# A change to a kernel

A Trainium2 kernel in raw Bass. Each change is traced through the code before it is run; then its result is given, and at the end why.

## The inputs

From the reference program:

~~~python
kernel_name = 'mk_early_fusion_d2_tok_img256_r4_7f3a3f'
~~~

The reference program's inputs, by name, type and shape:

~~~text
x: float32 [128, 1, 84, 84]
txt: float32 [128, 32, 64]
L0_tok_W: float32 [7, 64]
L0_tok_b: float32 [64]
L0_attn_c: float32 [1, 64, 64]
L0_ffn_router_w: float32 [8, 64]
L0_ffn_w1: float32 [8, 64, 64]
L0_ffn_b1: float32 [8, 64]
L0_ffn_w2: float32 [8, 64, 64]
L0_ffn_b2: float32 [8, 64]
L1_attn_Wq: float32 [64, 512]
L1_attn_Wk: float32 [64, 512]
L1_attn_Wv: float32 [64, 512]
L1_attn_Wo: float32 [512, 64]
L1_ffn_W1: float32 [64, 256]
L1_ffn_b1: float32 [256]
L1_ffn_Wg: float32 [256, 8]
L1_ffn_bg: float32 [8]
L1_ffn_Wd: float32 [8, 256, 64]
L1_ffn_bd: float32 [8, 64]
~~~

## The kernel

This version passes the check below. Parts that the changes do not touch are left out, as marked.

~~~python
import numpy as np
from contextlib import ExitStack
import concourse.bass as bass
from concourse import mybir
F32 = mybir.dt.float32
F32R = mybir.dt.float32r
ALU = mybir.AluOpType
ACT = mybir.ActivationFunctionType
AX_X = mybir.AxisListType.X
B = 128
IMG = 84
G8 = 8
T = 96
TI = G8 * G8
D = 64
NMAP = 7
NE = 8
HEADS = 8
GB = 4
GT = GB * T
NG = B // GB
CH = NE * D // 128
# ... lines 23 to 28 stand in the diff
BIAS_HIGH, BIAS_LOW = 64, 96
NEVER = -2.0 ** 100
def halves(ap, n):
    return ap.rearrange("p (b x) -> p b x", b=n)
def backwards(ap):
    *outer, (step, n) = [list(d) for d in ap.ap]
    return bass.AP(tensor=ap.tensor, offset=ap.offset + (n - 1) * step, ap=[*outer, [-step, n]])
def expert_outer(ap):
    return ap.rearrange("p (e c) -> p e c", e=NE)
def expert_inner(ap):
    return ap.rearrange("p (c e) -> p e c", e=NE)
def over(ap, n):
    return ap.unsqueeze(2).to_broadcast([ap.shape[0], ap.shape[1], n])
class Norm:
    def __init__(self, sb, sem, tag, nb):
        def two(name, cols):
# ... lines 45 to 83 left out
        self.high = sem(f"{tag}_high")
        self.low = sem(f"{tag}_low")
        self.turned = sem(f"{tag}_turned")
        self.stored = sem(f"{tag}_stored")
# ... lines 88 to 95 left out
def split_turn(nc, pe, S, ident, ps, t, q, first, n):
    for b in range(n):
        last = nc.tensor.transpose(ps[:, b * T:(b + 1) * T],
# ... lines 99 to 101 left out
def front(nc, sb, pb, sem, A, P):
    CB = 16
    NC = B // CB
    R = 4 * G8
    MAPS = NMAP * G8
    with ExitStack() as tmp:
        def scratch(name, shape, dt=F32):
            return tmp.enter_context(nc.sbuf_tensor(name, shape, dt))
        x = scratch("image", [IMG, B * IMG])
        rows = scratch("row_filters", [IMG, R])
        cols = scratch("col_filters", [IMG, 4 * MAPS])
# ... lines 113 to 120 left out
        gate2 = scratch("gate2_raw", [128, HC * NE])
        down2 = scratch("down2_raw", [128, HC * NE * D])
        bias_row, bias_turned, bias_low = (scratch(n, [BIAS_HIGH + 1, NE * D])[BIAS_HIGH:BIAS_HIGH + 1, :]
                                           for n in ("bd_raw", "bd_turned", "bd_low"))
        ones = scratch("ones_raw", [128, 128])
        zeros = scratch("zeros_raw", [128, 512])
# ... lines 127 to 133 stand in the diff
        cleared = sem("projection_cleared")
        bias_cleared = sem("biases_cleared")
        pick_cleared = sem("pick_cleared")
        projection = sem("projection_loaded")
# ... lines 138 to 143 left out
        stored = P["tokens_stored"]
        arrived, text = P["tokens_arrived"], P["text_arrived"]
        taps_loaded = sem("taps_loaded")
        loaded = sem("weights_loaded")
# ... lines 148 to 150 left out
        split = sem("weights_split")
        bias_split = sem("down_bias_split")
# ... lines 153 to 155 left out
        for s in range(2):
            at = slice(s * D, (s + 1) * D)
            loads += [(up[at, :].rearrange("p (e f) -> p e f", e=NE), w1),
                      (router[at, :], A["L0_ffn_router_w"].rearrange("e d -> d e")),
                      (wq[at, :], A["L1_attn_Wq"]), (wk[at, :], A["L1_attn_Wk"]), (wv[at, :], A["L1_attn_Wv"]),
                      (up2[at, :], A["L1_ffn_W1"])]
        loads += [(wo[:, :], A["L1_attn_Wo"].rearrange("(u h) c -> u (h c)", h=HEADS)),
                  (P["down"][:, :].rearrange("p (k c) -> p k c", k=CH),
                   A["L0_ffn_w2"].rearrange("(k two) f c -> (two f) k c", two=2)),
                  (P["up_bias"][:, :], A["L0_ffn_b1"].rearrange("(k two) f -> (two f) k", two=2)),
# ... lines 166 to 172 stand in the diff
        for k in range(HC):
            loads.append((down2[:, k * NE * D:(k + 1) * NE * D].rearrange("p (e c) -> p e c", e=NE),
                          A["L1_ffn_Wd"][:, k * 128:(k + 1) * 128, :].rearrange("e p c -> p e c")))
        n_loads = len(loads) * 16
        with nc.Block() as block:
            @block.sync
            def _(sp):
                sp.dma_start(rows[:, :], A["c_rows"]).then_inc(filters, 16)
                for k in range(NC):
                    sp.dma_start(x[:, k * CB * IMG:(k + 1) * CB * IMG].rearrange("p (b c) -> p b c", b=CB),
                                 A["x"][k * CB:(k + 1) * CB, 0].rearrange("b r c -> r b c")).then_inc(images[k], 16)
                    if k == 0:
                        sp.dma_start(cols[:, :], A["c_cols"]).then_inc(filters, 16)
# ... lines 186 to 188 left out
                for k in range(NC):
                    sp.wait_ge(evacuated, k + 1)
                    sp.dma_start(P["tok_dram"][k * CB:(k + 1) * CB].rearrange("b (i j) d -> (b i) (j d)", j=G8),
                                 tok[k % 4][:, :]).then_inc(stored[k % 4], 16)
                    if k in (1, 3):
                        for i in (k - 1, k):
                            sp.wait_ge(stored[i % 4], 16 * (i // 4 + 1))
                        n = 2 * CB
                        b0 = (k - 1) * CB
                        sp.dma_start(halves(P["h"][0:TI, b0 * D:(b0 + n) * D], n),
# ... lines 199 to 202 left out
            def _(pool):
                nc.gpsimd.memset(ones[:, :], 1.0).then_inc(zeroed, 1)
                nc.gpsimd.memset(zeros[:, :], 0.0).then_inc(zeroed, 1)
                nc.gpsimd.memset(cpad[:, :], 0.0).then_inc(zeroed, 1)
# ... lines 207 to 213 stand in the diff
                pool.wait_ge(cleared, 2)
                for j in range(G8):
                    pool.dma_start(proj[j:j + (NMAP - 1) * G8 + 1:G8, j * D:(j + 1) * D],
                                   A["L0_tok_W"]).then_inc(projection, 16)
                    pool.dma_start(proj[MAPS:MAPS + 1, j * D:(j + 1) * D],
                                   A["L0_tok_b"].unsqueeze(0)).then_inc(projection, 16)
# ... lines 220 to 241 stand in the diff
                    pe.wait_ge(images[k], 16)
                    if k >= 4:
                        pe.wait_ge(copied, k - 3)
                    for b in range(CB):
                        at = (k * CB + b) * IMG
                        last = nc.tensor.matmul(ps[k % 4][0:IMG, b * R:(b + 1) * R], x[:, at:at + IMG],
                                                rows[:, :], start=True, stop=True)
                    last.then_inc(filtered, 1)
                def column_filters(n):
                    pe.wait_ge(copied, 4 * n + 4)
                    for r in range(4):
                        last = nc.tensor.matmul(ps[4 + n][0:MAPS, :], cols[:, r * MAPS:(r + 1) * MAPS],
# ... lines 254 to 272 left out
                for i in range(4, NC):
                    project(i)
            @block.scalar
# ... lines 276 to 282 stand in the diff
                    act.wait_ge(projected, k + 1)
                    if k >= 4:
                        act.wait_ge(stored[k % 4], 16 * (k // 4))
                    nc.scalar.activation(tok[k % 4][:, :], ps[6 + k % 2][:, :], ACT.Copy).then_inc(evacuated, 1)
            @block.vector
            def _(dve):
# ... lines 289 to 301 left out
                dve.wait_ge(loaded, n_loads)
                count = [0]
                def done(ins):
                    count[0] += 1
                    ins.then_inc(split, 1)
                def both(high, low, src):
                    done(nc.vector.tensor_copy(high, src))
                    dve.wait_ge(split, count[0])
                    done(nc.vector.tensor_tensor(low, src, high.bitcast(F32), ALU.subtract))
                both(P["up_high"][:, :], P["up_low"][:, :], up[:, :])
# ... lines 312 to 325 stand in the diff
def convolution(nc, sb, pb, sem, A, P):
    QC = 4
    with ExitStack() as tmp:
        def scratch(name, shape, dt=F32):
            return tmp.enter_context(nc.sbuf_tensor(name, shape, dt))
# ... lines 331 to 334 left out
        stored, arrived = P["tokens_stored"], P["tokens_arrived"]
        wt = sem("weights_turned")
        wc = sem("weights_copied")
# ... lines 338 to 352 left out
        with nc.Block() as block:
# ... lines 354 to 374 left out
            def _(dve):
# ... lines 376 to 393 left out
                for n in range(D // QC):
                    dve.wait_ge(convolved, n + 1)
                    at = hv[:, n * QC:(n + 1) * QC, :]
# ... lines 397 to 452 left out
    step(nc.vector.tensor_reduce(largest, probs, axis=AX_X, op=ALU.max))
    step(nc.vector.tensor_tensor(ties, probs, over(largest, NE), ALU.is_equal))
    step(nc.vector.tensor_tensor(ties, ties, rank.unsqueeze(1).to_broadcast([p, n, NE]), ALU.mult))
    step(nc.vector.tensor_reduce(top, ties, axis=AX_X, op=ALU.max))
    step(nc.vector.tensor_tensor(out, ties, over(top, NE), ALU.is_equal))
def route(nc, sb, pb, sem, A, P):
    RB = 8
# ... lines 460 to 462 left out
    with ExitStack() as kept, ExitStack() as tmp:
        logits = kept.enter_context(nc.sbuf_tensor("logits", [T, B * NE], F32))
        def scratch(name, shape, dt=F32):
            return tmp.enter_context(nc.sbuf_tensor(name, shape, dt))
# ... lines 467 to 470 left out
        ps_turn = [pb(f"route_turn{i}", [128, 512]) for i in range(4)]
        ps_logit = [pb(f"route_logit{i}", [128, 512]) for i in range(2)]
        scored = sem("router_scored")
# ... lines 474 to 565 left out
        PER = 8
# ... lines 567 to 570 left out
        v3 = lambda t: t[:, :].rearrange("p (b e) -> p b e", e=NE)
# ... lines 572 to 640 left out
def nth_of_parity(g, q):
    return Half(g + (2 - q))
def within(edge, shift, low=0):
    return edge is None or low <= edge - shift < NG
def at_least(edge, shift, low):
    return edge is None or edge - shift >= low
def experts(nc, sb, pb, sem, A, P):
    with ExitStack() as tmp:
        def scratch(name, shape, dt=F32):
            return tmp.enter_context(nc.sbuf_tensor(name, shape, dt))
        L = Norm(scratch, sem, "ln3", GB)
        S = Split(scratch, sem, "ln3", GB)
        hidden = scratch("hidden", [128, CH * GT])
# ... lines 654 to 656 left out
        ps_up = [pb(f"ex_up{i}", [128, 512]) for i in range(2)]
# ... lines 658 to 660 left out
        upped = sem("ex_upped")
# ... lines 662 to 664 left out
        activated = sem("ex_activated")
        gated_ready = sem("ex_gated")
        downed = sem("ex_downed")
# ... lines 668 to 675 left out
        cols = lambda t, c: t[:, c * GT:(c + 1) * GT]
        RUN = (0, NG + 4, 6, NG - 1)
# ... lines 678 to 682 left out
                def body(g, q, edge):
                    if not within(edge, 0):
                        return
                    if at_least(edge, 0, 2):
                        sp.wait_ge(biased, g - 1)
                    sp.dma_start(gate[q][0:2 * NE, :].bitcast(F32).rearrange("r (b t) -> r b t", t=T),
                                 gates[:, q * GB:(q + 1) * GB, bass.ds((g - q) * (T // 2), T)]
                                 ).then_inc(gate_loaded[q], 16)
# ... lines 691 to 694 left out
                def down(g, q, c, edge):
                    pe.wait_ge(gated_ready, g * CH + (c + 1))
                    if c == 0:
                        if at_least(edge, 1, 1):
                            pe.wait_ge(copied, g)
                        for s in range(2):
                            rhs = gate[q][:, :].bitcast(F32).rearrange("p (m s t) -> p m s t", s=2, t=T)[:, :, s, :]
                            last = nc.tensor.matmul(ps_down[s * D:(s + 1) * D, 0:GT // 2], P["down_bias"][:, :], rhs,
                                                    start=True, stop=False)
                        last.then_inc(biased, 1)
                    for s in range(2):
                        rhs = cols(gated, c).rearrange("p (m s t) -> p m s t", s=2, t=T)[:, :, s, :]
                        last = nc.tensor.matmul(ps_down[s * D:(s + 1) * D, 0:GT // 2],
                                                P["down"][:, c * D:(c + 1) * D], rhs, start=False, stop=(c == CH - 1))
                    last.then_inc(downed, 1)
# ... lines 710 to 819 left out
                def body(g, q, edge):
                    if within(edge, 3):
                        norm_rstd(nc, pool, L, P["norm_consts"], g - 3, 1 - q)
                run_bodies(pool, body, *RUN)
def attention(nc, sb, pb, sem, A, P):
    with ExitStack() as tmp:
        def scratch(name, shape, dt=F32):
            return tmp.enter_context(nc.sbuf_tensor(name, shape, dt))
# ... lines 828 to 842 left out
        high = sem("at_xm_high")
        low = sem("at_xm_low")
        scored = sem("at_scored")
# ... lines 846 to 856 left out
        RUN = (-1, NG + 3, 5, NG - 2)
# ... lines 858 to 860 left out
        with nc.Block() as block:
            @block.sync
            def _(sp):
                def body(g, q, edge):
                    if within(edge, 4):
                        sp.wait_ge(updated, g - 3)
                        sp.dma_start(P["h_dram"][bass.ds((g - 4) * GB, GB)].rearrange("b t d -> t b d"),
                                     h_at(g - 4)).then_inc(h_stored, 16)
                    if not within(edge, 0):
                        return
                    if at_least(edge, 0, 2):
                        sp.wait_ge(scored, g * GB - GB)
                        sp.wait_ge(applied, g * GB - GB)
                    sp.dma_start(x[q][1][:, :].bitcast(F32),
                                 P["xs"][:, bass.ds(g * GT, GT)].bitcast(F32)).then_inc(staged[q], 16)
                    for half in range(2):
                        sp.dma_start(x[q][0][half * D:(half + 1) * D, :].bitcast(F32),
                                     P["xs"][(1 - half) * D:(2 - half) * D, bass.ds(g * GT, GT)].bitcast(F32)
                                     ).then_inc(staged[q], 16)
                    sp.dma_start(xt[q][:, :], P["xn"][:, bass.ds(g * GB * D, GB * D)]).then_inc(staged[q], 16)
# ... lines 881 to 883 left out
            def _(pe):
# ... lines 885 to 916 left out
                def body(g, q, edge):
                    for b in range(GB):
# ... lines 919 to 946 left out
                        if b == 3 and within(edge, 1):
                            pe.wait_ge(copied, g)
                            for m in range(GB // 2):
                                last = nc.tensor.transpose(ps_misc[0:T, m * 128:(m + 1) * 128],
# ... lines 951 to 954 left out
            def _(act):
                def body(g, q, edge):
# ... lines 957 to 984 left out
            def _(dve):
# ... lines 986 to 994 left out
                def body(g, q, edge):
                    ahead, main, mid, tail, last = (within(edge, s) for s in (-1, 0, 1, 2, 3))
# ... lines 997 to 1027 left out
                    if mid:
                        dve.wait_ge(turned_back, g)
                        nc.vector.scalar_tensor_tensor(
                            out=h_at(g - 1), in0=ps_misc[0:T, 0:GB * D].rearrange("p (b x) -> p b x", b=GB),
                            scalar=0.0, in1=h_at(g - 1), op0=ALU.max, op1=ALU.add).then_inc(updated, 1)
                run_bodies(dve, body, *RUN)
            @block.gpsimd
            def _(pool):
                def body(g, q, edge):
                    if within(edge, 2):
                        norm_rstd(nc, pool, L, P["norm_consts"], g - 2, q)
                run_bodies(pool, body, *RUN)
def last_layer(nc, sb, pb, sem, A, P):
    with ExitStack() as tmp:
        def scratch(name, shape, dt=F32):
            return tmp.enter_context(nc.sbuf_tensor(name, shape, dt))
# ... lines 1044 to 1054 stand in the diff
        total = scratch("exp_total", [128, NT])
        share = [scratch(f"probability{i}", [128, NT]) for i in range(2)]
# ... lines 1057 to 1075 stand in the diff
        less_ready = sem("la_less_ready")
        warped = sem("la_warped")
        share_step = sem("la_share_step")
        scaled = sem("la_scaled")
        finished = sem("la_finished")
        loaded = [sem(f"la_residual_loaded{i}") for i in range(2)]
        stored = [sem(f"la_stored{i}") for i in range(2)]
        by_tile = lambda t: t.rearrange("b t d -> (b t) d").rearrange("(n p) d -> p n d", p=128)
# ... lines 1084 to 1095 stand in the diff
                def body(g, q, edge):
                    if within(edge, 0):
# ... lines 1098 to 1132 stand in the diff
                def up(g, edge):
# ... lines 1134 to 1231 stand in the diff
                def rest(g, q, c):
# ... lines 1233 to 1263 stand in the diff
                                            ALU.add).then_inc(share_step, 1)
                    dve.wait_ge(share_step, g * SHARE + 1)
                    nc.vector.reciprocal(inverse[:, :], inverse[:, :]).then_inc(share_step, 1)
                    dve.wait_ge(share_step, g * SHARE + 2)
                    nc.vector.tensor_reduce(total[:, :], v3(inverse), axis=AX_X, op=ALU.add).then_inc(share_step, 1)
                    dve.wait_ge(share_step, g * SHARE + 3)
                    nc.vector.tensor_scalar(total[:, :], total[:, :], 2.0, float(-NE), ALU.mult,
                                            ALU.add).then_inc(share_step, 1)
                    dve.wait_ge(share_step, g * SHARE + 4)
                    if at_least(edge, 0, 2):
# ... lines 1274 to 1288 stand in the diff
    gates_dram = nc.dram_tensor("gates_dram", (8 * 2 * NE, B // 8 * T), F32, kind="Internal").ap()
    h_dram = nc.dram_tensor("h_dram", (B, T, D), F32, kind="Internal").ap()
    cpad_dram = nc.dram_tensor("cpad_dram", (D, 2 * T), F32, kind="Internal").ap()
    with ExitStack() as ctx:
        def sb(name, shape, dt=F32):
            return ctx.enter_context(nc.sbuf_tensor(name, shape, dt))
        def sem(name):
            return ctx.enter_context(nc.semaphore(name))
        P = dict(
            h=sb("h", [T, B * D]),
            up_high=sb("up_high", [128, NE * D], F32R), up_low=sb("up_low", [128, NE * D], F32R),
            router=sb("router", [128, 2 * NE], F32R),
            down=sb("down", [128, CH * D]), up_bias=sb("up_bias", [128, CH]), down_bias=sb("down_bias", [128, D]),
            sel=sb("sel", [128, CH * 128], F32R),
            score_high=sb("score_high", [128, HEADS * D], F32R), score_low=sb("score_low", [128, HEADS * D], F32R),
# ... lines 1304 to 1312 stand in the diff
            tokens_arrived=[sem(f"tokens_arrived{i}") for i in range(4)], text_arrived=sem("text_arrived"),
            tok_dram=tok_dram, cpad_dram=cpad_dram, gates=gates_dram, h_dram=h_dram)
        def phase(fn):
            with ExitStack() as banks:
                fn(nc, sb, lambda name, shape: banks.enter_context(nc.psum_tensor(name, shape, F32)), sem, A, P)
# ... lines 1318 to 1331 left out
def _resize(n):
    scale = n / G8
# ... lines 1334 to 1336 left out
def _constants():
# ... lines 1338 to 1346 left out
    rows = np.concatenate([f.T for f in filt], 1)
    maps = [(0, 0), (1, 0), (0, 1), (1, 1), (3, 2), (2, 3), (3, 3)]
    cols = np.zeros((IMG, 4, NMAP, G8))
    for m, (r, c) in enumerate(maps):
        cols[:, r, m, :] = filt[c].T
# ... lines 1352 to 1365 stand in the diff
def kernel(**inputs):
    import concourse.bacc as bacc
    from concourse.bass_utils import run_bass_kernel_spmd
    nc = bacc.Bacc("TRN2", target_bir_lowering=False, num_devices=1)
    arrays, A = {}, {}
    for name, a in [(n, inputs[n]) for n in _INS] + list(_constants().items()):
        a = np.ascontiguousarray(a)
        arrays[f"in_{name}"] = a
        A[name] = nc.dram_tensor(f"in_{name}", a.shape, mybir.dt.from_np(a.dtype), kind="ExternalInput").ap()
    A["out"] = nc.dram_tensor("out_0", (B, T, D), F32, kind="ExternalOutput").ap()
# ... lines 1376 to 1378 left out
~~~

## The check

Each version is built for the chip and then run in the instruction-level simulator with its race detector on. The run must end, and the outputs must be finite and agree with the reference within bounds. A version can fail by a data race, a semaphore race, a deadlock, NaN or inf, wrong values, a read of memory that it has not written, or a refusal by the build. The simulator fills memory that was never written with NaN and refuses most reads of bytes that still belong to an earlier tile.

## Change 1, to the kernel above

~~~diff
--- before.py
+++ after.py
@@ -23,6 +23,7 @@
 HID = 256
 HC = HID // 128
 NT = GT // 128
+WIDE = NE * D + NE
 LB = 16
 NLG = B // LB
 EPS = 1e-5
@@ -127,7 +128,7 @@
         taps = scratch("taps", [D, D])
         cpad = scratch("cpad", [D, 2 * T])
         sel_raw = scratch("sel_raw", [2 * NE, CH * 128])
-        pick_raw = scratch("pick_raw", [2 * NE * NT, NT * NE])
+        pick_raw = scratch("pick_raw", [2 * NE, NE])
         ps = [pb(f"front_ps{i}", [128, 512]) for i in range(8)]
         filters = sem("filters_loaded")
         images = [sem(f"image_loaded{k}") for k in range(NC)]
@@ -166,7 +167,7 @@
                   (P["down_bias"][0:NE, :], A["L0_ffn_b2"]), (P["down_bias"][NE:2 * NE, :], A["L0_ffn_b2"]),
                   (P["up2_bias"][:, :], A["L1_ffn_b1"].rearrange("(k p) -> p k", p=128)),
                   (gate2[:, :].rearrange("p (k e) -> p k e", k=HC), A["L1_ffn_Wg"].rearrange("(k p) e -> p k e", p=128)),
-                  (P["gate2_bias"][0:NE, :], A["L1_ffn_bg"].unsqueeze(1)),
+                  (P["gate2_bias"][:, :], A["L1_ffn_bg"].unsqueeze(0).to_broadcast([128, NE])),
                   (bias_row[:, :].rearrange("a (e c) -> a e c", e=NE), A["L1_ffn_bd"].unsqueeze(0)),
                   (P["ident"][:, :], A["c_ident"]), (P["rank"][:, :], A["c_rank"]),
                   (sel_raw[:, :], A["c_sel"]), (pick_raw[:, :], A["c_pick"])]
@@ -207,7 +208,6 @@
                 nc.gpsimd.memset(P["norm_consts"][0][:, :], -0.5)
                 nc.gpsimd.memset(P["norm_consts"][1][:, :], D * EPS)
                 nc.gpsimd.memset(P["down_bias"][:, :], 0.0).then_inc(bias_cleared, 1)
-                nc.gpsimd.memset(P["gate2_bias"][:, :], 0.0).then_inc(bias_cleared, 1)
                 nc.gpsimd.memset(proj[:, :], 0.0).then_inc(cleared, 1)
                 nc.gpsimd.memset(maps[:, :], 1.0).then_inc(cleared, 1)
                 nc.gpsimd.memset(P["pick"][:, :].bitcast(F32), 0.0).then_inc(pick_cleared, 1)
@@ -220,22 +220,18 @@
                 pool.wait_ge(projection, 2 * G8 * 16)
                 pool.wait_ge(loaded, n_loads)
                 pool.wait_ge(pick_cleared, 1)
-                nc.gpsimd.tensor_copy(
-                    P["pick"][0:2 * NE * NT, :].rearrange("p (n c e) -> p n c e", n=NT, e=NE),
-                    pick_raw[:, :].rearrange("p (n e) -> p n e", n=NT).unsqueeze(2).to_broadcast(
-                        [2 * NE * NT, NT, D, NE]))
-                each = [1, NT, NE * D]
-                of_tiles = lambda row: P["pick"][row:row + 1, :].rearrange("p (n x) -> p n x", n=NT)
+                nc.gpsimd.tensor_copy(P["pick"][0:2 * NE, :].rearrange("p (c e) -> p c e", e=NE),
+                                      pick_raw[:, :].unsqueeze(1).to_broadcast([2 * NE, D, NE]))
+                nc.gpsimd.tensor_copy(P["ident_rounded"][:, :], P["ident"][:, :])
                 nc.gpsimd.tensor_copy(expert_inner(bias_turned[:, :]), expert_outer(bias_row[:, :])).then_inc(bias_split, 1)
                 pool.wait_ge(bias_split, 1)
-                nc.gpsimd.tensor_copy(of_tiles(BIAS_HIGH), bias_turned[:, :].unsqueeze(1).to_broadcast(each)
-                                      ).then_inc(bias_split, 1)
+                nc.gpsimd.tensor_copy(P["pick"][BIAS_HIGH:BIAS_HIGH + 1, :], bias_turned[:, :]).then_inc(bias_split, 1)
                 pool.wait_ge(bias_split, 2)
                 nc.gpsimd.tensor_tensor(bias_low[:, :], bias_turned[:, :],
-                                        P["pick"][BIAS_HIGH:BIAS_HIGH + 1, 0:NE * D].bitcast(F32),
+                                        P["pick"][BIAS_HIGH:BIAS_HIGH + 1, :].bitcast(F32),
                                         ALU.subtract).then_inc(bias_split, 1)
                 pool.wait_ge(bias_split, 3)
-                nc.gpsimd.tensor_copy(of_tiles(BIAS_LOW), bias_low[:, :].unsqueeze(1).to_broadcast(each))
+                nc.gpsimd.tensor_copy(P["pick"][BIAS_LOW:BIAS_LOW + 1, :], bias_low[:, :])
             @block.tensor
             def _(pe):
                 def row_filters(k):
@@ -276,7 +272,7 @@
             def _(act):
                 with nc.allow_non_contiguous_dma(reason="a few small transposed weights"):
                     act.dma_start(taps[:, :], A["L0_attn_c"][0]).then_inc(taps_loaded, 16)
-                    act.wait_ge(bias_cleared, 2)
+                    act.wait_ge(bias_cleared, 1)
                     for dst, src in loads:
                         act.dma_start(dst, src).then_inc(loaded, 16)
                 for k in range(NC):
@@ -312,14 +308,10 @@
                 both(P["router"][:, 0:NE], P["router"][:, NE:2 * NE], router[:, :])
                 both(P["up2_high"][:, :], P["up2_low"][:, :], up2[:, :])
                 for k in range(HC):
-                    at = slice(k * NE * D, (k + 1) * NE * D)
+                    at, gate_at = slice(k * WIDE, k * WIDE + NE * D), slice(k * WIDE + NE * D, (k + 1) * WIDE)
                     both(expert_inner(P["down2_high"][:, at]), expert_inner(P["down2_low"][:, at]),
-                         expert_outer(down2[:, at]))
-                done(nc.vector.tensor_copy(P["gate2"][:, :], zeros[:, 0:HC * 128]))
-                dve.wait_ge(split, count[0])
-                for k in range(HC):
-                    both(P["gate2"][:, k * 128:k * 128 + NE], P["gate2"][:, k * 128 + NE:k * 128 + 2 * NE],
-                         gate2[:, k * NE:(k + 1) * NE])
+                         expert_outer(down2[:, k * NE * D:(k + 1) * NE * D]))
+                    both(P["down2_high"][:, gate_at], P["down2_low"][:, gate_at], gate2[:, k * NE:(k + 1) * NE])
                 done(nc.vector.tensor_copy(P["sel"][:, :], zeros[:, :]))
                 dve.wait_ge(split, count[0])
                 done(nc.vector.tensor_copy(P["sel"][0:2 * NE, :], sel_raw[:, :]))
@@ -1044,11 +1036,10 @@
         hidden = scratch("hidden2", [128, HC * GT])
         hh = [scratch(f"hidden_high{i}", [128, HC * GT], F32R) for i in range(2)]
         hl = [scratch(f"hidden_low{i}", [128, HC * GT], F32R) for i in range(2)]
-        lt = scratch("logits_turned", [128, GT])
         small = scratch("logits_now", [128, NT * NE])
         largest = scratch("largest_logit", [128, NT])
-        marks = scratch("marks", [128, 128])
-        marks_turned = [scratch(f"marks_turned{i}", [128, 128], F32R) for i in range(2)]
+        marks = [scratch(f"marks{i}", [128, 128], F32R) for i in range(NT)]
+        marks_turned = [scratch(f"marks_turned{i}", [128, 128], F32R) for i in range(NT)]
         less = [scratch(f"logits_less_max{i}", [128, NT * NE]) for i in range(2)]
         warp = scratch("logit_tanh", [128, NT * NE])
         inverse = scratch("inverse", [128, NT * NE])
@@ -1057,19 +1048,16 @@
         y = [scratch(f"chosen_output{i}", [128, NT * D]) for i in range(2)]
         hs = [scratch(f"residual{i}", [128, NT * D]) for i in range(2)]
         ps_up = [pb(f"la_up{i}", [128, 512]) for i in range(HC)]
-        ps_logit = pb("la_logit", [128, 512])
-        ps_turn = pb("la_turn", [128, 512])
-        ps_y = [pb(f"la_y{i}", [128, 512]) for i in range(NT)]
+        ps_y = [pb(f"la_y{i}", [128, 1024]) for i in range(NT)]
         upped = sem("la_upped")
         activated = sem("la_activated")
         high = sem("la_high")
         low = sem("la_low")
         scored = sem("la_scored")
-        logit_copied = sem("la_logit_copied")
-        logit_turned = sem("la_logit_turned")
         choice_step = sem("la_choice_step")
+        marks_cleared = sem("la_marks_cleared")
         marked = sem("la_marked")
-        marks_cleared = sem("la_marks_cleared")
+        marks_ready = sem("la_marks_turned")
         marks_copied = sem("la_marks_copied")
         downed = sem("la_downed")
         picked = sem("la_picked")
@@ -1084,12 +1072,11 @@
         h_tiles, out_tiles = by_tile(P["h_dram"]), by_tile(A["out"])
         tiles = lambda t: t[:, :].rearrange("p (n d) -> p n d", d=D)
         cols = lambda t, c: t[:, c * GT:(c + 1) * GT]
-        of_marks = marks[:, 0:2 * NE * NT].rearrange("p (n s e) -> p n s e", s=2, e=NE)
         v3 = lambda t: t[:, :].rearrange("p (n e) -> p n e", e=NE)
-        CHOICE = 4
-        MARKS = NT * 128
+        turned_at = lambda t: ps_up[t % 2][:, GT:GT + 128]
+        CHOICE = 2
         SHARE = 5
-        RUN = (-1, NG, 3, NG - 2)
+        RUN = (-1, NG + 1, 3, NG - 2)
         with nc.Block() as block:
             @block.sync
             def _(sp):
@@ -1098,35 +1085,47 @@
                         if at_least(edge, 0, 2):
                             sp.wait_ge(finished, g - 1)
                         sp.dma_start(tiles(hs[q]), h_tiles[:, bass.ds(g * NT, NT), :]).then_inc(loaded[q], 16)
-                    if within(edge, 1):
-                        sp.wait_ge(finished, g)
-                        sp.dma_start(out_tiles[:, bass.ds((g - 1) * NT, NT), :], tiles(y[1 - q])
-                                     ).then_inc(stored[1 - q], 16)
+                    if within(edge, 2):
+                        sp.wait_ge(finished, g - 1)
+                        sp.dma_start(out_tiles[:, bass.ds((g - 2) * NT, NT), :], tiles(y[q])).then_inc(stored[q], 16)
                 run_bodies(sp, body, *RUN)
                 for s in stored:
                     sp.wait_ge(s, 16 * (NG // 2))
             @block.gpsimd
             def _(pool):
-                nc.gpsimd.memset(marks[:, :], 0.0).then_inc(marks_cleared, 1)
-                pool.wait_ge(marks_cleared, 1)
-                for row in (BIAS_HIGH, BIAS_LOW):
-                    nc.gpsimd.memset(marks[:, row:row + 1], 1.0).then_inc(marks_cleared, 1)
+                for t in marks:
+                    nc.gpsimd.memset(t[:, :].bitcast(F32), 0.0).then_inc(marks_cleared, 1)
+                pool.wait_ge(marks_cleared, NT)
+                for t in marks:
+                    for row in (BIAS_HIGH, BIAS_LOW):
+                        nc.gpsimd.memset(t[:, row:row + 1].bitcast(F32), 1.0).then_inc(marks_cleared, 1)
+                pool.wait_ge(marks_cleared, 3 * NT)
+                def mark(g, t, edge):
+                    n = g * NT + t
+                    pool.wait_ge(choice_step, (n + 1) * CHOICE)
+                    if at_least(edge, 0, 1):
+                        pool.wait_ge(marks_ready, n - 2)
+                    for i, op in enumerate((ALU.is_lt, ALU.is_ge)):
+                        nc.gpsimd.tensor_tensor(marks[t][:, i * NE:(i + 1) * NE], small[:, t * NE:(t + 1) * NE],
+                                                largest[:, t:t + 1].to_broadcast([128, NE]), op).then_inc(marked, 1)
                 def body(g, q, edge):
                     if within(edge, 1):
-                        pool.wait_ge(share_step, g * SHARE)
-                        pool.wait_ge(picked, g * NT)
-                        nc.gpsimd.tensor_tensor(tiles(y[1 - q]), tiles(y[1 - q]), over(share[1 - q][:, :], D),
+                        mark(g - 1, 2, None if edge is None else edge - 1)
+                        if at_least(edge, 1, 2):
+                            pool.wait_ge(warped, g - 2)
+                        nc.gpsimd.tensor_tensor(v3(less[1 - q]), v3(small), over(largest[:, :], NE),
+                                                ALU.subtract).then_inc(less_ready, 1)
+                    if within(edge, 2):
+                        pool.wait_ge(share_step, (g - 1) * SHARE)
+                        pool.wait_ge(picked, (g - 1) * NT)
+                        nc.gpsimd.tensor_tensor(tiles(y[q]), tiles(y[q]), over(share[q][:, :], D),
                                                 ALU.mult).then_inc(scaled, 1)
-                        pool.wait_ge(loaded[1 - q], nth_of_parity(g - 1, 1 - q) * 16)
-                        pool.wait_ge(scaled, g)
-                        nc.gpsimd.tensor_tensor(y[1 - q][:, :], y[1 - q][:, :], hs[1 - q][:, :],
-                                                ALU.add).then_inc(finished, 1)
+                        pool.wait_ge(loaded[q], nth_of_parity(g - 2, q) * 16)
+                        pool.wait_ge(scaled, g - 1)
+                        nc.gpsimd.tensor_tensor(y[q][:, :], y[q][:, :], hs[q][:, :], ALU.add).then_inc(finished, 1)
                     if within(edge, 0):
-                        pool.wait_ge(choice_step, g * CHOICE + 2)
-                        if at_least(edge, 0, 2):
-                            pool.wait_ge(warped, g - 1)
-                        nc.gpsimd.tensor_tensor(v3(less[q]), v3(small), over(largest[:, :], NE),
-                                                ALU.subtract).then_inc(less_ready, 1)
+                        mark(g, 0, edge)
+                        mark(g, 1, edge)
                 run_bodies(pool, body, *RUN)
             @block.tensor
             def _(pe):
@@ -1134,98 +1133,109 @@
                     for c in range(HC):
                         if at_least(edge, -1, 1):
                             pe.wait_ge(activated, g * HC + (c + 1))
+                        if c == 0 and at_least(edge, 0, 1):
+                            pe.wait_ge(marks_copied, g * NT - 1)
                         x = P["xs"][:, bass.ds((g + 1) * GT, GT)]
                         nc.tensor.matmul(ps_up[c][:, 0:GT], P["up2_high"][:, c * 128:(c + 1) * 128], x,
                                          start=True, stop=False)
                         nc.tensor.matmul(ps_up[c][:, 0:GT], P["up2_low"][:, c * 128:(c + 1) * 128], x,
                                          start=False, stop=True).then_inc(upped, 1)
-                def turn(g, edge):
-                    pe.wait_ge(logit_copied, g + 1)
-                    if at_least(edge, 0, 1):
-                        pe.wait_ge(choice_step, (g - 1) * CHOICE + 1)
-                        pe.wait_ge(marks_copied, g)
-                    for t in range(NT):
-                        last = nc.tensor.transpose(ps_turn[:, t * 128:(t + 1) * 128],
-                                                   lt[:, t * 128:(t + 1) * 128], P["ident"][:, :])
-                    last.then_inc(logit_turned, 1)
-                def down(g, q, t, edge):
-                    if t == 0:
-                        pe.wait_ge(low, (g + 1) * HC)
-                    if at_least(edge, 0, 1):
-                        pe.wait_ge(picked, (g - 1) * NT + (t + 1))
-                    out = ps_y[t][:, :]
-                    tb = lambda c: slice(c * GT + t * 128, c * GT + (t + 1) * 128)
-                    wc = lambda c: slice(c * 512, (c + 1) * 512)
-                    for c in range(HC):
-                        nc.tensor.matmul(out, hh[q][:, tb(c)], P["down2_high"][:, wc(c)], start=(c == 0), stop=False)
-                        nc.tensor.matmul(out, hh[q][:, tb(c)], P["down2_low"][:, wc(c)], start=False, stop=False)
-                        nc.tensor.matmul(out, hl[q][:, tb(c)], P["down2_high"][:, wc(c)], start=False, stop=False)
-                def mark(g):
-                    pe.wait_ge(choice_step, (g + 1) * CHOICE)
-                    nc.tensor.transpose(ps_turn[:, MARKS:MARKS + 128], marks[:, :], P["ident"][:, :]).then_inc(marked, 1)
-                def bias_and_pick(g, q, t):
-                    if t == 0:
-                        pe.wait_ge(marks_copied, g + 1)
-                    nc.tensor.matmul(ps_y[t][:, :], marks_turned[q][:, :], P["pick"][:, t * 512:(t + 1) * 512],
-                                     start=False, stop=True).then_inc(downed, 1)
-                def logits(g, q, edge):
-                    pe.wait_ge(low, (g + 2) * HC)
-                    if at_least(edge, -1, 1):
-                        pe.wait_ge(logit_copied, g + 1)
-                    for c in range(HC):
-                        for h in (hh, hl):
-                            last = nc.tensor.matmul(ps_logit[:, 0:GT], P["gate2"][:, c * 128:(c + 1) * 128],
-                                                    cols(h[1 - q], c), start=(c == 0 and h is hh),
-                                                    stop=(c == HC - 1 and h is hl))
-                    last.then_inc(scored, 1)
-                def body(g, q, edge):
+                def down(g, q, t, edge, third):
+                    if third == 0:
+                        if t == 0:
+                            pe.wait_ge(low, (g + 1) * HC)
+                        if at_least(edge, 0, 1):
+                            pe.wait_ge(picked, g * NT + t - 2)
+                    for i in (2 * third, 2 * third + 1):
+                        c, factor = i // 3, i % 3
+                        tokens = slice(c * GT + t * 128, c * GT + (t + 1) * 128)
+                        h = hl if factor == 2 else hh
+                        w = P["down2_low"] if factor == 1 else P["down2_high"]
+                        for a, b in ((0, 256), (256, WIDE)):
+                            last = nc.tensor.matmul(ps_y[t][:, 2 * a:2 * a + b - a], h[q][:, tokens],
+                                                    w[:, c * WIDE + a:c * WIDE + b], start=(i == 0), stop=False,
+                                                    skip_group_check=True)
+                    if third == 2:
+                        last.then_inc(scored, 1)
+                def turn_marks(g, t, edge, up_to):
+                    n = g * NT + t
+                    pe.wait_ge(marked, (n + 1) * 2)
+                    pe.wait_ge(activated, up_to)
+                    if at_least(edge, 0, 1) or t:
+                        pe.wait_ge(marks_copied, n)
+                    nc.tensor.matmul(turned_at(t), marks[t][:, :], P["ident_rounded"][:, :], start=True,
+                                     stop=True).then_inc(marks_ready, 1)
+                def bias_and_pick(g, t):
+                    pe.wait_ge(marks_copied, g * NT + (t + 1))
+                    for a in (0, 256):
+                        last = nc.tensor.matmul(ps_y[t][:, 2 * a:2 * a + 256], marks_turned[t][:, :],
+                                                P["pick"][:, a:a + 256], start=False, stop=True, skip_group_check=True)
+                    last.then_inc(downed, 1)
+                def body(g, q, edge):
+                    main, mid = within(edge, 0), within(edge, 1)
+                    before = None if edge is None else edge - 1
+                    up_to = (g + 2) * HC if within(edge, -1) else NG * HC
                     if within(edge, -1):
                         up(g, edge)
-                    if within(edge, 0):
-                        turn(g, edge)
-                        down(g, q, 0, edge)
-                        mark(g)
-                        down(g, q, 1, edge)
-                        bias_and_pick(g, q, 0)
-                        bias_and_pick(g, q, 1)
-                        down(g, q, 2, edge)
-                        bias_and_pick(g, q, 2)
-                    if within(edge, -1):
-                        logits(g, q, edge)
+                    if main:
+                        down(g, q, 0, edge, 0)
+                    if mid:
+                        bias_and_pick(g - 1, 1)
+                    if main:
+                        down(g, q, 0, edge, 1)
+                    if mid:
+                        turn_marks(g - 1, 2, before, up_to)
+                    if main:
+                        down(g, q, 0, edge, 2)
+                        down(g, q, 1, edge, 0)
+                    if mid:
+                        bias_and_pick(g - 1, 2)
+                    if main:
+                        down(g, q, 1, edge, 1)
+                        turn_marks(g, 0, edge, up_to)
+                        down(g, q, 1, edge, 2)
+                        down(g, q, 2, edge, 0)
+                        bias_and_pick(g, 0)
+                        down(g, q, 2, edge, 1)
+                        turn_marks(g, 1, edge, up_to)
+                        down(g, q, 2, edge, 2)
                 run_bodies(pe, body, *RUN)
             @block.scalar
             def _(act):
-                def hidden_units(g, q, edge):
-                    for c in range(HC):
-                        if at_least(edge, -1, 1):
-                            act.wait_ge(low, g * HC + (c + 1))
-                        act.wait_ge(upped, (g + 1) * HC + (c + 1))
-                        nc.scalar.activation(cols(hidden, c), ps_up[c][:, 0:GT], ACT.Gelu,
-                                             bias=P["up2_bias"][:, c:c + 1]).then_inc(activated, 1)
-                    if at_least(edge, -1, 2):
-                        act.wait_ge(downed, g * NT)
-                    for c in range(HC):
-                        act.wait_ge(activated, (g + 1) * HC + (c + 1))
-                        nc.scalar.activation(cols(hh[1 - q], c), cols(hidden, c), ACT.Copy).then_inc(high, 1)
-                def body(g, q, edge):
-                    if within(edge, -1):
-                        hidden_units(g, q, edge)
+                def unit(g, c, edge):
+                    if at_least(edge, -1, 1):
+                        act.wait_ge(low, g * HC + (c + 1))
+                    act.wait_ge(upped, (g + 1) * HC + (c + 1))
+                    nc.scalar.activation(cols(hidden, c), ps_up[c][:, 0:GT], ACT.Gelu,
+                                         bias=P["up2_bias"][:, c:c + 1]).then_inc(activated, 1)
+                def copy_marks(g, t, edge):
+                    n = g * NT + t
+                    act.wait_ge(marks_ready, n + 1)
+                    if at_least(edge, 0, 1):
+                        act.wait_ge(downed, n - 2)
+                    nc.scalar.activation(marks_turned[t][:, :], turned_at(t), ACT.Copy).then_inc(marks_copied, 1)
+                def body(g, q, edge):
+                    ahead = within(edge, -1)
+                    if ahead:
+                        unit(g, 0, edge)
+                        unit(g, 1, edge)
+                    if within(edge, 1):
+                        copy_marks(g - 1, 2, None if edge is None else edge - 1)
+                    if ahead:
+                        if at_least(edge, -1, 2):
+                            act.wait_ge(scored, g * NT)
+                        for c in range(HC):
+                            act.wait_ge(activated, (g + 1) * HC + (c + 1))
+                            nc.scalar.activation(cols(hh[1 - q], c), cols(hidden, c), ACT.Copy).then_inc(high, 1)
                     if within(edge, 0):
-                        act.wait_ge(marked, g + 1)
-                        if at_least(edge, 0, 2):
-                            act.wait_ge(downed, (g - 1) * NT)
-                        nc.scalar.activation(marks_turned[q][:, :], ps_turn[:, MARKS:MARKS + 128],
-                                             ACT.Copy).then_inc(marks_copied, 1)
-                        act.wait_ge(less_ready, g + 1)
-                        if at_least(edge, 0, 1):
-                            act.wait_ge(share_step, (g - 1) * SHARE + 1)
-                        nc.scalar.activation(warp[:, :], less[q][:, :], ACT.Tanh, scale=0.5).then_inc(warped, 1)
-                    if within(edge, -1):
-                        act.wait_ge(scored, g + 2)
-                        if at_least(edge, -1, 1):
-                            act.wait_ge(logit_turned, g + 1)
-                        nc.scalar.activation(lt[:, :], ps_logit[:, 0:GT], ACT.Identity,
-                                             bias=P["gate2_bias"][:, 0:1]).then_inc(logit_copied, 1)
+                        copy_marks(g, 0, edge)
+                    if within(edge, 1):
+                        act.wait_ge(less_ready, g)
+                        if at_least(edge, 1, 1):
+                            act.wait_ge(share_step, (g - 2) * SHARE + 1)
+                        nc.scalar.activation(warp[:, :], less[1 - q][:, :], ACT.Tanh, scale=0.5).then_inc(warped, 1)
+                    if within(edge, 0):
+                        copy_marks(g, 1, edge)
                 run_bodies(act, body, *RUN)
             @block.vector
             def _(dve):
@@ -1233,31 +1243,25 @@
                     dve.wait_ge(high, g * HC + (c + 1))
                     nc.vector.tensor_tensor(cols(hl[q], c), cols(hidden, c), cols(hh[q], c).bitcast(F32),
                                             ALU.subtract).then_inc(low, 1)
-                def choose(g, q, edge):
-                    dve.wait_ge(logit_turned, g + 1)
-                    if at_least(edge, 0, 1):
+                def choose(g, t, edge):
+                    n = g * NT + t
+                    dve.wait_ge(scored, n + 1)
+                    if t == 0 and at_least(edge, 0, 1):
                         dve.wait_ge(less_ready, g)
-                    nc.vector.tensor_reduce(
-                        v3(small), ps_turn[:, 0:NT * 128].rearrange("p (n c) -> p n c", n=NT)[:, :, 0:2 * NE]
-                        .rearrange("p n (two e) -> p n e two", two=2),
-                        axis=AX_X, op=ALU.add).then_inc(choice_step, 1)
-                    dve.wait_ge(choice_step, g * CHOICE + 1)
-                    nc.vector.tensor_reduce(largest[:, :], v3(small), axis=AX_X, op=ALU.max).then_inc(choice_step, 1)
-                    dve.wait_ge(choice_step, g * CHOICE + 2)
-                    if edge == 0:
-                        dve.wait_ge(marks_cleared, 3)
-                    else:
-                        dve.wait_ge(marked, g)
-                    for i, op in enumerate((ALU.is_lt, ALU.is_ge)):
-                        nc.vector.tensor_tensor(of_marks[:, :, i, :], v3(small), over(largest[:, :], NE),
-                                                op).then_inc(choice_step, 1)
+                    nc.vector.tensor_tensor(small[:, t * NE:(t + 1) * NE], ps_y[t][:, 768:768 + NE],
+                                            P["gate2_bias"][:, :], ALU.add).then_inc(choice_step, 1)
+                    dve.wait_ge(choice_step, n * CHOICE + 1)
+                    nc.vector.tensor_reduce(largest[:, t:t + 1], small[:, t * NE:(t + 1) * NE], axis=AX_X,
+                                            op=ALU.max).then_inc(choice_step, 1)
                 def pick(g, q, t, edge):
                     if t == 0 and at_least(edge, 0, 2):
                         dve.wait_ge(stored[q], nth_of_parity(g - 2, q) * 16)
                     dve.wait_ge(downed, g * NT + (t + 1))
-                    nc.vector.tensor_reduce(y[q][:, t * D:(t + 1) * D],
-                                            ps_y[t][:, :].rearrange("p (c e) -> p c e", e=NE),
-                                            axis=AX_X, op=ALU.max).then_inc(picked, 1)
+                    nc.vector.tensor_reduce(
+                        halves(y[q][:, t * D:(t + 1) * D], 2),
+                        ps_y[t][:, :].rearrange("p (s n) -> p s n", s=2)[:, :, 0:256].rearrange(
+                            "p s (c e) -> p s c e", e=NE),
+                        axis=AX_X, op=ALU.max).then_inc(picked, 1)
                 def probability(g, q, edge):
                     dve.wait_ge(warped, g + 1)
                     nc.vector.tensor_scalar(inverse[:, :], warp[:, :], -1.0, 1.0, ALU.mult,
@@ -1274,15 +1278,27 @@
                         dve.wait_ge(scaled, g - 1)
                     nc.vector.reciprocal(share[q][:, :], total[:, :]).then_inc(share_step, 1)
                 def body(g, q, edge):
-                    if within(edge, 0):
-                        choose(g, q, edge)
-                    if within(edge, -1):
+                    ahead, main, mid = (within(edge, s) for s in (-1, 0, 1))
+                    before = None if edge is None else edge - 1
+                    if mid:
+                        choose(g - 1, 2, before)
+                        pick(g - 1, 1 - q, 1, before)
+                    if edge == 0:
+                        dve.wait_ge(marks_cleared, 3 * NT)
+                    if main:
+                        choose(g, 0, edge)
+                    if ahead:
                         rest(g + 1, 1 - q, 0)
+                    if mid:
+                        pick(g - 1, 1 - q, 2, before)
+                    if main:
+                        choose(g, 1, edge)
+                    if ahead:
                         rest(g + 1, 1 - q, 1)
-                    if within(edge, 0):
-                        probability(g, q, edge)
-                        for t in range(NT):
-                            pick(g, q, t, edge)
+                    if main:
+                        pick(g, q, 0, edge)
+                    if mid:
+                        probability(g - 1, 1 - q, before)
                 run_bodies(dve, body, *RUN)
 def program(nc, A):
     tok_dram = nc.dram_tensor("tok_dram", (B, TI, D), F32, kind="Internal").ap()
@@ -1304,9 +1320,9 @@
             value=sb("value", [128, CH * D]),
             up2_high=sb("up2_high", [128, HID], F32R), up2_low=sb("up2_low", [128, HID], F32R),
             up2_bias=sb("up2_bias", [128, HC]),
-            gate2=sb("gate2", [128, HC * 128], F32R), gate2_bias=sb("gate2_bias", [128, 1]),
-            down2_high=sb("down2_high", [128, HC * NE * D], F32R), down2_low=sb("down2_low", [128, HC * NE * D], F32R),
-            pick=sb("pick", [128, NT * NE * D], F32R),
+            gate2_bias=sb("gate2_bias", [128, NE]),
+            down2_high=sb("down2_high", [128, HC * WIDE], F32R), down2_low=sb("down2_low", [128, HC * WIDE], F32R),
+            pick=sb("pick", [128, NE * D], F32R), ident_rounded=sb("ident_rounded", [128, 128], F32R),
             ident=sb("ident", [128, 128]), rank=sb("rank", [T, NE]),
             norm_consts=[sb(f"norm_consts{i}", [T, LB]) for i in range(2)],
             tokens_stored=[sem(f"tokens_stored{i}") for i in range(4)],
@@ -1352,14 +1368,11 @@
     sel = np.zeros((2, NE, CH, 2, D))
     for e in range(NE):
         sel[:, e, e // 2, e % 2, :] = 1.0
-    pick = np.zeros((NT, 2, NE, NT, NE))
-    for t in range(NT):
-        pick[t, 0, :, t, :] = NEVER * np.eye(NE)
-        pick[t, 1, :, t, :] = NEVER * np.triu(np.ones((NE, NE)), 1)
+    pick = NEVER * np.stack([np.eye(NE), np.triu(np.ones((NE, NE)), 1)])
     f = np.float32
     return {"c_rows": rows.astype(f), "c_cols": cols.reshape(IMG, -1).astype(f), "c_ident": np.eye(128, dtype=f),
             "c_rank": np.tile(NE - np.arange(NE, dtype=f), (T, 1)), "c_sel": sel.reshape(2 * NE, CH * 128).astype(f),
-            "c_pick": pick.reshape(2 * NE * NT, NT * NE).astype(f)}
+            "c_pick": pick.reshape(2 * NE, NE).astype(f)}
 _INS = ['x', 'txt', 'L0_tok_W', 'L0_tok_b', 'L0_attn_c', 'L0_ffn_router_w', 'L0_ffn_w1', 'L0_ffn_b1', 'L0_ffn_w2',
         'L0_ffn_b2', 'L1_attn_Wq', 'L1_attn_Wk', 'L1_attn_Wv', 'L1_attn_Wo', 'L1_ffn_W1', 'L1_ffn_b1', 'L1_ffn_Wg',
         'L1_ffn_bg', 'L1_ffn_Wd', 'L1_ffn_bd']
~~~

### Trace

1. Hunks in order.
- `WIDE = NE * D + NE` = 520.
- `pick_raw` shrinks to [16, 8] and `gate2_bias` becomes a [128, 8] broadcast load. Its memset goes, and `bias_cleared` is waited at 1.
- Pool setup of `pick` is now [128, 512], with a new `ident_rounded`.
- `down2_high/low` carry 8 gate columns per chunk; `gate2` goes.
- Last layer: `lt`, `ps_logit` and `ps_turn` go, there are three `marks` and three `marks_turned`, and `ps_y` becomes [128, 1024].
- `CHOICE = 2`, `RUN` end is NG+1, and the bodies of all five engines are reordered.
- `c_pick` is reshaped.

2. Setup. `bias_cleared` has one printed increment left, from the `down_bias` memset, and the wait is 1. `gate2_bias` is filled whole by its DMA: [1, 8] broadcast on the source side to 128 rows, so no memset is owed. A source may repeat. `loads` keeps its length, and `n_loads` is computed from it.

3. `pick`: memset of all rows, wait `pick_cleared`, then rows 0:16 as (c e), row 64 and row 96. `bias_split` goes 1, 2, 3 with a wait before each dependent read. The last copy reads `bias_low` after 3. `ident_rounded` is copied after `loaded`, so `ident` is present. The two [8, 8] blocks give NEVER to losers and to experts after a winner, as before.

4. `down2`, k=0: 0:512 and 512:520; k=1: 520:1032 and 1032:1040. The width is HC * 520 = 1040, so every column is written. `both` waits on its own count, and dropping the `gate2` copies drops their waits with them. SBUF shrinks overall.

5. PSUM space: `ps_up` 2 banks, `ps_y` 3 x 4 KiB = 6 banks, total 8. Does a matmul cross a bank? For (0, 256) the output is 0:256. For (256, 520) it is 512:776, 264 columns in the second bank. Each half has its own `start` at i=0, one per bank, so neither clears the other. Logits sit at 512+256 = 768, which matches `ps_y[t][:, 768:768 + NE]`. The pick reads 0:256 of both halves, never 256:512.

6. Is the read of logits before the `stop` matmul safe? `scored` sits on the last down matmul, and the PSUM page of the Trainium skill allows a synchronised read of a partial sum. The next write to that bank, `bias_and_pick`, waits `marks_copied`, which follows `marks_ready`, `marked` and `choice_step`, so choose has finished. No bank conflict there. `skip_group_check=True` is set on these matmuls.

7. `turned_at(t)` is `ps_up[t % 2][:, 384:512]`, sharing a bank with the hidden units. At g=5, up waits `marks_copied` >= 14, and copies for n=0..13 include (4,1), the last turn before it. Turn (4,2) follows and waits `activated` >= 14. unit(5,1) waits `upped` 14 and raises `activated` to 14, so ACT has finished reading both banks. Turn (5,0) waits `marks_copied` 15, the copy of (4,2) from the same bank 0. Its `start=True` clears bits only, and no sum is open in that bank.

8. The turn matmul gives marks.T @ I, both operands F32R and values 0 or 1, so it is exact. Columns 64 and 96 hold ones and the rest zeros. `marks_cleared` reaches 3, then 9, matching both waits.

9. Buffer reuse. mark(n) waits `marks_ready` n-2, which means turn n-3 is done, the last user of that slot. copy_marks waits `downed` n-2, bias n-3. down(g,t) waits `picked` 3g+t-2, and pick (g-1,t) is number 3(g-1)+t+1, equal. PE, DVE, Pool and ACT all run (g-1,2), (g,0), (g,1) in rising n, and picks run (g-1,1), (g-1,2), (g,0), also rising.

10. `small` and `largest`: choose(g,0) waits `less_ready` g, the subtraction for group g-1, issued after all its marks. The later tiles follow on DVE. `less[1-q]` waits `warped` g-2, i.e. group g-3. `warp` waits the first share step of g-2. hh for g+1 waits `scored` 3g, all downs of g-1.

11. Deadlock, middle trip g=5.
- PE: up, down(5,0) first third, which needs `picked` 13 from DVE body 4. bias(4,1) needs `marks_copied` 14, from ACT body 4.
- DVE: choose(4,2) needs `scored` 15 from body 4. Pool then marks n=14.
- PE turns it. ACT copies it after its two units, then writes hh.
- DVE: pick(4,1) after bias(4,1), then choose(5,0) needs `less_ready` 5 and `scored` 16, whose PE predecessors are met.
- down(5,1) needs `picked` 14, already given. bias(4,2) follows, so pick(4,2) runs.
- turn(5,0) needs mark(5,0). Pool first needs `share_step` 20 and `picked` 12, both from body 4.
- bias(5,0) follows down(5,2), whose wait of 15 is met by pick(4,2). No cycle.

12. First trips. Body -1: only up, units, high copies and rests. Body 0: DVE waits `marks_cleared` 9, and turn(0,0) waits `activated` 4, given by body 0's units. Body 1: turn(0,2) passes `before`=0, still waiting `marks_copied` 2 because t is true.

13. Last trips, NG=32. Body 31: no up, `up_to` = 64, which `activated` has reached. Body 32: mid work for group 31. Body 33: Pool waits `share_step` 160 and `picked` 96, then `finished` 32, and SP stores. `run_bodies` is left out; the old end NG with shift 1, and attention's NG+3 with shift 4, both need the end inclusive, so NG+1 with shift 2 agrees. The steady start 3 satisfies `at_least(edge, 1, 2)`.

14. y and stores: pick(g,0) waits `stored[q]` for g-2, which follows `finished` g-1, and the store of group g cannot start before that. The hs reload waits `finished` g-1 too.

15. Operand legality. Pool touches only SBUF. DVE's choose has one PSUM input. The reduce has a [128, 2, 32, 8] input against a [128, 2, 32] output. Comparison on Pool with an F32R result is new; the Trainium skill does not forbid it or list it, so some doubt stays. Logits lose only the low x low product, of order 1e-7 relative or less, too small to matter except at near ties.

16. Weighing: no fault was followed to a failure. The riskiest new access is the turned marks sharing banks with `ps_up`, closed by `pe.wait_ge(activated, up_to)` and `pe.wait_ge(marks_copied, g * NT - 1)`. The remaining doubt is a builder rule on Pool comparisons. A pass is forecast.

Verdict before the run: it passes the check (chance of passing: 82 in 100).

### Result

The version was refused by the build.

~~~text
AssertionError: tensor_tensor on nc.gpsimd: is_lt with in0 dt.float32, in1 dt.float32 and out dt.float32r has no Pool-engine datapath: with a floating-point out the Pool engine runs only pow, or add, subtract and mult on floating-point inputs (neuron-cc: NCC_IBIR766 "the Pool engine only supports pow/add/subtract/mult for float TensorTensor", or NCC_IXCG966 / NCC_IXCG083 when in0 is a 32- or 64-bit integer); use nc.vector.tensor_tensor
  line 1129, in _: run_bodies(pool, body, *RUN)
  line 621, in run_bodies: body(g, g % 2, g)
  line 1127, in body: mark(g, 0, edge)
  line 1109, in mark: nc.gpsimd.tensor_tensor(marks[t][:, i * NE:(i + 1) * NE], small[:, t * NE:(t + 1) * NE],
~~~

## Trying a fix

The message rejects `is_lt` on `nc.gpsimd` with float32 inputs and a float32r output: Pool's `tensor_tensor` has only pow, add, subtract and mult for a floating-point output. The change moved both comparisons from Vector into Pool's `mark`; `mark(g, 0, edge)` is merely the first call built, and `ALU.is_ge` in the same loop has the same fault. Step 15 left this as a doubt. The other printed Pool `tensor_tensor` calls use subtract, mult or add. A repair can produce both marks on Vector after each tile's maximum, keep two `marked` increments per tile and guard reuse of `marks[t]`. The end of `choose` already has `n` and the operands there. Pool's subtraction then needs its own wait for all three tiles: 3 times 2 per group, so `g * (NT * CHOICE)`.

~~~diff
--- before.py
+++ after.py
@@ -1101,15 +1101,7 @@
                         nc.gpsimd.memset(t[:, row:row + 1].bitcast(F32), 1.0).then_inc(marks_cleared, 1)
                 pool.wait_ge(marks_cleared, 3 * NT)
-                def mark(g, t, edge):
-                    n = g * NT + t
-                    pool.wait_ge(choice_step, (n + 1) * CHOICE)
-                    if at_least(edge, 0, 1):
-                        pool.wait_ge(marks_ready, n - 2)
-                    for i, op in enumerate((ALU.is_lt, ALU.is_ge)):
-                        nc.gpsimd.tensor_tensor(marks[t][:, i * NE:(i + 1) * NE], small[:, t * NE:(t + 1) * NE],
-                                                largest[:, t:t + 1].to_broadcast([128, NE]), op).then_inc(marked, 1)
                 def body(g, q, edge):
                     if within(edge, 1):
-                        mark(g - 1, 2, None if edge is None else edge - 1)
+                        pool.wait_ge(choice_step, g * (NT * CHOICE))
                         if at_least(edge, 1, 2):
                             pool.wait_ge(warped, g - 2)
@@ -1124,7 +1116,4 @@
                         pool.wait_ge(scaled, g - 1)
                         nc.gpsimd.tensor_tensor(y[q][:, :], y[q][:, :], hs[q][:, :], ALU.add).then_inc(finished, 1)
-                    if within(edge, 0):
-                        mark(g, 0, edge)
-                        mark(g, 1, edge)
                 run_bodies(pool, body, *RUN)
             @block.tensor
@@ -1254,4 +1243,10 @@
                     nc.vector.tensor_reduce(largest[:, t:t + 1], small[:, t * NE:(t + 1) * NE], axis=AX_X,
                                             op=ALU.max).then_inc(choice_step, 1)
+                    dve.wait_ge(choice_step, (n + 1) * CHOICE)
+                    if at_least(edge, 0, 1):
+                        dve.wait_ge(marks_ready, n - 2)
+                    for i, op in enumerate((ALU.is_lt, ALU.is_ge)):
+                        nc.vector.tensor_tensor(marks[t][:, i * NE:(i + 1) * NE], small[:, t * NE:(t + 1) * NE],
+                                                largest[:, t:t + 1].to_broadcast([128, NE]), op).then_inc(marked, 1)
                 def pick(g, q, t, edge):
                     if t == 0 and at_least(edge, 0, 2):
~~~

Vector compared these operands before, so the refused datapath is gone. `marked` still gains two per tile. Turn n-3 precedes the last down matmul of tile n on PE, so the new `marks_ready` wait adds no cycle after `scored`. The next write of `small` follows `less_ready` and, through PE's `marked` wait, the comparisons. `marks_cleared` is already awaited by Vector. The remaining risk is a fault elsewhere in the reordered phase that the refusal hid; a pass is likelier. Chance of passing: 77 in 100.

The patched version failed with a data race.

~~~text
RaceCondition: Serialization hazard (Pool instruction with Q7 core 4 reading SBUF partitions 64-79 then Pool instruction with Q7 core 0 reading SBUF partitions 64-79): the earlier instruction is Pool instruction #31 and engine Pool is only synchronized with Pool instructions through #13 when the current instruction issues; two Q7 cores both reading, or both writing, the same 16 SBUF partitions at the same time can corrupt data and hang the Pool engine (seen on trn2 hardware). Make the Pool engine wait for the earlier instruction's completion before it issues the current one.
Earlier instruction:
I-121 :  PL TensorCopy out=[dt.float32r@ident_rounded_set:[[128, 128], [1, 128]]] in=[dt.float32@ident_set:[[128, 128], [1, 128]]] 
Current instruction:
[cut]
~~~

### A second try, on top of the first

The build now accepts the kernel, so the first fault is gone; a second one, hidden by the refusal, shows in `front`. The earlier instruction is the new copy of `ident` into `ident_rounded`: 128 partitions from partition 0, so Q7 core 4 reads 64-79. The current instruction is cut, but the next Pool compute instruction printed is the copy of `bias_row` into `bias_turned`. Both are row `BIAS_HIGH` = 64, and cores count from the start partition, so core 0 reads 64-79. Nothing between them waits for #31. The old `pick` copy covered only 48 partitions and missed that row; the change added the full-height copy. The repair can signal that copy and wait for it. Moving it last would only reverse the hazard. The later row copies already follow `bias_split`, so this wait covers them.

~~~diff
--- before.py
+++ after.py
@@ -223,5 +223,6 @@
                 nc.gpsimd.tensor_copy(P["pick"][0:2 * NE, :].rearrange("p (c e) -> p c e", e=NE),
                                       pick_raw[:, :].unsqueeze(1).to_broadcast([2 * NE, D, NE]))
-                nc.gpsimd.tensor_copy(P["ident_rounded"][:, :], P["ident"][:, :])
+                nc.gpsimd.tensor_copy(P["ident_rounded"][:, :], P["ident"][:, :]).then_inc(pick_cleared, 1)
+                pool.wait_ge(pick_cleared, 2)
                 nc.gpsimd.tensor_copy(expert_inner(bias_turned[:, :]), expert_outer(bias_row[:, :])).then_inc(bias_split, 1)
                 pool.wait_ge(bias_split, 1)
~~~

`pick_cleared` has one printed increment, awaited at 1 before this copy, so the second is ordered after that wait and makes 2. Core 0 then touches row 64 only when core 4 has finished, and row 96 is covered too. The `pick` copy before it uses core 0 on partitions 0-15, as the full copy does. In `last_layer` the printed Pool operands start at partition 0. What remains is an unseen fault in the rewritten last layer. Chance of passing: 78 in 100.

The patched version passed the check.

The run confirms that the build takes the comparisons on Vector and that the wait removes the race; the patched version was not run on a chip. Both patches cure their faults. Given up are Pool as the place of the comparisons and any overlap of the `ident_rounded` and `bias_turned` copies. The copy could also go to Vector beside the other roundings after `loaded`. The moved `marks_ready` wait, which `scored` already implies, was not tested alone.

## Why change 1 failed

The deciding rule comes from the build's message: Pool's `tensor_tensor` has a short operator list for floating-point outputs, without comparisons. Before the change the comparisons stood on Vector.

The hidden second fault has its rule in the race report: a Pool instruction must wait for an earlier one if different Q7 cores both read, or both write, the same 16 partitions in the two. Before the change, the copy ahead of the bias row stayed below that row, so no other core was reading there.

On a chip. The build refuses this version, so no program exists and nothing reaches a chip.

The trace in hindsight. Step 15 failed on the deciding point. It noticed that "Comparison on Pool with an F32R result is new", but left it as "some doubt", and step 16 forecast a pass. Step 16 also named the turned marks in the `ps_up` banks as the riskiest new access, which they were not.

The printed code gave warning: outside `mark`, every printed Pool `tensor_tensor` uses `ALU.subtract`, `ALU.mult` or `ALU.add`, and the diff moves the comparisons of the old `choose` under `nc.gpsimd`. That could raise the suspicion; the exact operator list came with the message.

Step 3 missed the second fault. It followed the semaphores and the dependent reads, but not which Q7 core serves which partitions, so a full-height copy next to a one-row copy starting at partition 64 passed unnoticed. Two reads with no data dependency between them can still need a wait on Pool.

The semaphore counts recomputed from the trace hold: `picked` 13 for `down(5,0)`, `marks_copied` 14 and 15 for `up` and `turn_marks` at g=5, `share_step` 160 in the last body. They did not bear on either fault.

To carry over. When a change moves a `tensor_tensor` from the vector engine to Pool, check the ALU op together with input and output dtypes against what Pool supports: with floating-point outputs the message allows only pow, or add, subtract and mult on floating-point inputs, so comparisons are refused. When it adds, moves or widens a Pool instruction, also count the Q7 cores from each operand's start partition. Where two Pool instructions, adjacent or not, both read or both write the same 16 partitions through different cores, or one reads what a different core wrote in the other, the later one needs a wait or an explicit drain that covers the earlier one's completion.
